# A change to a kernel

A Trainium2 kernel in raw Bass. Each change is traced through the code before it is run; then its result is given, and at the end why.

## The inputs

From the reference program:

~~~python
kernel_name = 'mk_gps_d1_gnn_r16_3d0857'
~~~

The reference program's inputs, by name, type and shape:

~~~text
x: float32 [3125, 256]
src: int32 [100000]
dst: int32 [100000]
edge_attr_3: float32 [100000, 3]
L0_gnn_W1: float32 [256, 259]
L0_gnn_b1: float32 [256]
L0_gnn_W2: float32 [256, 512]
L0_mix_Wq: float32 [4, 256, 256]
L0_mix_Wk: float32 [4, 256, 256]
L0_mix_Wv: float32 [4, 256, 256]
L0_mix_Wo: float32 [4, 256, 256]
L0_mix_bo: float32 [4, 256]
L0_mix_ln1_g: float32 [4, 256]
L0_mix_ln1_b: float32 [4, 256]
L0_mix_W1: float32 [4, 256, 1024]
L0_mix_b1: float32 [4, 1024]
L0_mix_W2: float32 [4, 1024, 256]
L0_mix_b2: float32 [4, 256]
L0_mix_ln2_g: float32 [4, 256]
L0_mix_ln2_b: float32 [4, 256]
L0_ffn_gate_w: float32 [256, 16]
L0_ffn_gate_b: float32 [16]
L0_ffn_w1: float32 [16, 256, 512]
L0_ffn_b1: float32 [16, 512]
L0_ffn_w2: float32 [16, 512, 256]
L0_ffn_b2: float32 [16, 256]
L0_ffn_gamma: float32 [256]
L0_ffn_beta: float32 [256]
~~~

## The kernel

This version passes the check below. Parts that the changes do not touch are left out, as marked.

~~~python
import concourse.bass as bass
from concourse import mybir
from contextlib import ExitStack
INPUTS = ['x', 'src', 'dst', 'edge_attr_3', 'L0_gnn_W1', 'L0_gnn_b1', 'L0_gnn_W2',
          'L0_mix_Wq', 'L0_mix_Wk', 'L0_mix_Wv', 'L0_mix_Wo', 'L0_mix_bo', 'L0_mix_ln1_g', 'L0_mix_ln1_b',
          'L0_mix_W1', 'L0_mix_b1', 'L0_mix_W2', 'L0_mix_b2', 'L0_mix_ln2_g', 'L0_mix_ln2_b',
          'L0_ffn_gate_w', 'L0_ffn_gate_b', 'L0_ffn_w1', 'L0_ffn_b1', 'L0_ffn_w2', 'L0_ffn_b2',
          'L0_ffn_gamma', 'L0_ffn_beta']
def build(nc, x, src, dst, edge_attr, gnn_W1, gnn_b1, gnn_W2,
          Wq, Wk, Wv, Wo, bo, ln1_g, ln1_b, W1, b1, W2, b2, ln2_g, ln2_b,
          gate_w, gate_b, ew1, eb1, ew2, eb2, gamma, beta, out):
    f32, f32r, bf16, i32 = mybir.dt.float32, mybir.dt.float32r, mybir.dt.bfloat16, mybir.dt.int32
    ALU, ACT, AX = mybir.AluOpType, mybir.ActivationFunctionType, mybir.AxisListType
    ds = bass.ds
    N, D = x.shape
    T = 125
    NT = N // T
    GT = 5
    NG = NT // GT
    KD = D // 128
    L = Wq.shape[0]
    H, DH = 8, D // 8
    FF = W1.shape[2]
    NF = FF // 128
    SCALE = DH ** -0.25
# ... lines 26 to 28 left out
    E = src.shape[0]
    ET = 125
    ST = 4
    SE = ST * ET
    NS = E // SE
    EP = 100
    EC = NS // EP
    NPAIR = NS + NT - 1
    PG = 2
    NEG = NPAIR // PG
    PQ = NPAIR // EC
    AC = EC * ST
    ROUNDS = -(-NS * NT // NPAIR)
    EA = 3
    NE, F = ew1.shape[0], ew1.shape[2]
# ... lines 44 to 50 stand in the diff
    P_d = dram("P_d", (N, D), f32)
    attr_d = dram("attr_d", (NPAIR, ST, 32, ET), bf16)
    brow_d = dram("brow_d", (2 * L, 3, D), bf16)
    slot_in = dram("slot_in", (MT * SL, D), f32)
    slot_out = dram("slot_out", (MT * SL, D), f32)
    with ExitStack() as ctx:
        def sb(name, shape, dt=f32):
            return ctx.enter_context(nc.sbuf_tensor(name, shape, dt))
        def pb(name, shape, dt=f32):
            return ctx.enter_context(nc.psum_tensor(name, shape, dt))
        def sem(name):
            return ctx.enter_context(nc.semaphore(name))
        X = sb("X", [T, NT * D])
        agg = sb("agg", [T, NT * D])
        ident = sb("ident", [128, 128])
# ... lines 66 to 73 left out
        W1_s = sb("W1_s", [128, KD, FF])
        W2_s = sb("W2_s", [128, NF, D])
# ... lines 76 to 86 left out
        TT = sb("TT", [128, KD, GT * T])
        QT = sb("QT", [128, KD, GT * T])
        V5 = sb("V5", [T, GT, KD, 129])
        eT = sb("eT", [128, KD, GT * T])
        hid = sb("hid", [128, NF, GT * T])
        M_s = sb("M_s", [128, KD, D])
# ... lines 93 to 119 left out
        G = sb("G", [ET, PG * ST, D])
# ... lines 121 to 136 left out
        bank = [pb(f"bank{i}", [128, 512]) for i in range(8)]
        edge_bank, sum_bank = (bank[1], bank[2]), bank[3]
        RING = [bank[4], bank[6], bank[7]]
        ROW = [bank[5], bank[0]]
        SC = hid[:, :, :].rearrange("p f n -> p (f n)")
        LG = sb("LG", [T, NT * NE])
        V5x = eT[:, :, :].rearrange("p k n -> p (k n)")
        dst_tiles = eT[0:EP, :, :].rearrange("p k n -> p (k n)")[:, 0:EC * SE].bitcast(i32)
        n_bc, lo_bc, junk = SC[0:PQ, 0:NS], SC[0:PQ, NS:2 * NS], SC[0:PQ, 2 * NS:3 * NS]
        spread = SC[0:EP, 3 * NS:3 * NS + 2 * EC * EP].rearrange("p (c q) -> p c q", q=EP)
        above = SC[0:EP, 4000:4000 + 2 * EC * (NT - 1)].rearrange("p (c b) -> p c b", b=NT - 1)
        src_rows = SC[0:PQ, 0:EC * SE]
# ... lines 149 to 158 stand in the diff
        hlb = sb("hlb", [EP, 2 * EC])
        rcnt = sb("rcnt", [1, 1])
        rjunk = sb("rjunk", [1, ROUNDS])
        gW1 = W1_s[:, :, 0:D + EA]
        gW2 = W2_s[:, 0:4, :].rearrange("p (k a) d -> p k (a d)", k=KD)
        w4 = sb("w4", [128, KD, 4])
        w4r = sb("w4r", [128, KD, 4])
# ... lines 166 to 193 left out
        ste = sb("ste", [T, NE])
        onee = sb("onee", [T, NT])
        ejf = sb("ejf", [1, MT])
        ej_row = sb("ej_row", [1, MT], i32)
        pos1f = sb("pos1f", [T, NT])
        pos2f = sb("pos2f", [T, NT])
        pos1 = sb("pos1", [T, NT], i32)
# ... lines 201 to 211 stand in the diff
        u5 = SC[0:T, 0:GT * D].rearrange("p (j d) -> p j d", d=D)
        zerob = yo[0]
        browf, browr = (xT[i][0:2 * L, :, :].rearrange("p k n -> p (k n)") for i in range(2))
        x_in = [sem(f"x_in{i}") for i in range(NG)]
        gw_in, par_in, dst_in, br_in, late_in = sem("gw_in"), sem("par_in"), sem("dst_in"), sem("br_in"), sem("late_in")
        consts, cdep, wparts_done, ws_done, wT_T, wT_cp = (sem(n) for n in ("consts", "cdep", "wparts_done", "ws_done", "wT_T", "wT_cp"))
        brp_done, brow_out, brow_z = sem("brp_done"), sem("brow_out"), sem("brow_z")
# ... lines 219 to 229 stand in the diff
        g_in = [sem(f"g_in{i}") for i in range(PG * ST)]
        at_in = [sem(f"at_in{i}") for i in range(PG)]
        settle_pool, settle_dve, settle_act, settle_pe = (sem(f"settle_{n}") for n in ("pool", "dve", "act", "pe"))
        lnc_done = sem("lnc_done")
        ring_full, ring_act, row_full, row_dve = (sem(n) for n in ("ring_full", "ring_act", "row_full", "row_dve"))
        hn_done = sem("hn_done")
        wA_in, wQ_in, wF_in = sem("wA_in"), sem("wQ_in"), sem("wF_in")
        a_stat, a_aggr, a_mv, a_std, a_rstd = (sem(n) for n in ("a_stat", "a_aggr", "a_mv", "a_std", "a_rstd"))
        b_stat, b_aggr, b_std, b_rstd = (sem(n) for n in ("b_stat", "b_aggr", "b_std", "b_rstd"))
        l_init, k_max, m_new, nb_done, cd_done, m_cp, corr_done = (sem(n) for n in (
            "l_init", "k_max", "m_new", "nb_done", "cd_done", "m_cp", "corr_done"))
        cn_done, rk_done = sem("cn_done"), sem("rk_done")
        q_max, q_exp, q_sum, q_rec, q_norm = (sem(n) for n in ("q_max", "q_exp", "q_sum", "q_rec", "q_norm"))
        c_in, c_agg, c_ss, c_nrm, c_rn, c_y, c_stat, c_aggr, c_std, c_rstd, c_zcp = (sem(n) for n in (
# ... lines 244 to 250 stand in the diff
        def tile(buf, t, n=1):
            return buf[:, ds(t * D, n * D)]
        RING_GA, RING_GB = 2 * GT + 4, 3 * GT + 2 * NF
        ROW_GA, ROW_GB = GT + 2, 3 * GT
        RING_A, RING_L = NT, NG * RING_GA + 1 + NG * RING_GB
        ROW_A, ROW_L = NT, NG * ROW_GA + KD + NG * ROW_GB
        RING_C, ROW_C = RING_A + L * RING_L, ROW_A + L * ROW_L
        RING_E, ROW_E = RING_C + 3 * NT, ROW_C + 2 * NT
# ... lines 259 to 277 left out
        def pe_edges(ge, group, s, first=False):
# ... lines 279 to 285 left out
        def act_edges(ge, s):
            for k in range(2):
                nc.scalar.wait_ge(z_done, ge * 2 + (k + 5))
                nc.scalar.activation(zr[:, s, k, :], z[:, k, :], ACT.Relu).then_inc(r_done, 1)
# ... lines 290 to 293 left out
        def dve_acc(ge, reg):
# ... lines 295 to 297 left out
            nc.vector.tensor_tensor(part, sum_bank[0:T, 0:D], part, ALU.add).then_inc(acc_done, 1)
# ... lines 299 to 305 left out
        def dve_edges(e, ge, group, s, first=False, last=False):
# ... lines 307 to 310 left out
            for k in range(2):
# ... lines 312 to 314 left out
                nc.vector.tensor_tensor(z[:, k, :], edge_bank[k][0:ET, :],
                                        G[:, ST * s + 2 * k:ST * s + 2 * k + 2, :].rearrange("p j d -> p (j d)"),
                                        ALU.add).then_inc(z_done, 1)
# ... lines 318 to 322 left out
        def pool_edges(r):
            def group(e, ge, s):
                nc.gpsimd.tensor_copy(stage[s][:, :], src_T[:, ds(e * (PG * ST), PG * ST)]).then_inc(st_ready, 1)
                v = nc.gpsimd.snap(ge + 1)
                nc.gpsimd.wait_ge(st_ready, v)
                nc.gpsimd.sem_inc(settle_pool, 1)
                for j in range(PG * ST):
                    if j % 2 == 0:
                        v = nc.gpsimd.snap(ge * (2 * PG) + (j // 2 + 1))
                        nc.gpsimd.wait_ge(z_done, v)
                        nc.gpsimd.sem_inc(settle_pool, 1)
# ... lines 334 to 341 stand in the diff
                    group(i * 2 + s, i * 2 + s + r * NEG, s)
        def sp_attr(ge, e, s, first=False):
            if not first:
                nc.sync.wait_ge(e_done, ge * 2 - 2)
            nc.sync.dma_start(aT[:, s, :], attr_flat[ds(e * 128, 128), :]).then_inc(at_in[s], 16)
        attr_flat = attr_d.rearrange("q i r e -> (q i r) e")
        def dve_tables_a(r):
            ts = [0]
            def step(ins):
                ts[0] += 1
                ins.then_inc(t_step, 1)
                nc.vector.wait_ge(t_step, r * (2 * EC + 2) + ts[0])
            if not isinstance(r, int):
                nc.vector.tensor_scalar(pid[:, :], pid[:, :], float(NPAIR), None, ALU.add).then_inc(pid_done, 1)
# ... lines 356 to 360 left out
            nc.vector.tensor_scalar(tile_i[:, :], tile_f[:, :], float(NS - 1), None, ALU.min).then_inc(t_idx, 1)
# ... lines 362 to 364 left out
            nc.vector.tensor_tensor(spread_b, ident[0:PQ, 0:PQ].unsqueeze(1).to_broadcast([PQ, EC, PQ]),
                                    blkc[:, :].unsqueeze(2).to_broadcast([PQ, EC, PQ]), ALU.mult).then_inc(t_cast, 1)
        def dve_tables_b(r):
            nc.vector.wait_ge(rows_in, r * (3 * EC * 16) + 3 * EC * 16)
            nc.vector.tensor_copy(src_rows, src_rows.bitcast(i32)).then_inc(t_cast, 1)
            nc.vector.tensor_tensor(dst_rows.rearrange("p (c e) -> p c e", e=SE),
                                    dst_rows.bitcast(i32).rearrange("p (c e) -> p c e", e=SE),
                                    blk125[:, :].unsqueeze(2).to_broadcast([PQ, EC, SE]), ALU.subtract).then_inc(t_cast, 1)
# ... lines 373 to 382 stand in the diff
                nc.vector.wait_ge(a_split, r * (4 * AC) + 4 * c + 2)
                nc.vector.tensor_copy(ax[:, 3:6, :], ar).then_inc(a_split, 1)
                nc.vector.wait_ge(a_split, r * (4 * AC) + 4 * c + 3)
                nc.vector.tensor_tensor(ax[:, 6:9, :], ar, ax[:, 3:6, :], ALU.subtract).then_inc(a_split, 1)
        def pool_tables_a(r):
            v = nc.gpsimd.snap(r + 1) if not isinstance(r, int) else r + 1
            nc.gpsimd.wait_ge(t_idx, v)
            nc.gpsimd.sem_inc(settle_pool, 1)
            for c in range(EC):
                for rows, table, w in ((src_rows.bitcast(i32), src.rearrange("(t e) -> t e", e=SE), SE),
                                       (dst_rows.bitcast(i32), dst.rearrange("(t e) -> t e", e=SE), SE),
# ... lines 394 to 412 stand in the diff
            nc.tensor.matmul(bank[6][0:1, 0:NPAIR], ones[0:PQ, 0:1], flat, start=True, stop=True).then_inc(t_T, 1)
            for b, rows in ((1, src_rows), (3, dst_rows)):
                nc.tensor.wait_ge(t_cast, r * 3 + 2 + b // 2)
                for c in range(AC):
                    ins = nc.tensor.transpose(bank[b + c // ST][0:ET, PQ * (c % ST):PQ * (c % ST) + PQ], rows[:, c * ET:(c + 1) * ET],
                                              ident[0:PQ, 0:PQ])
                ins.then_inc(t_T, 1)
        def act_tables(r):
            nc.scalar.wait_ge(t_T, r * 3 + 1)
            nc.scalar.activation(blk_row[0:1, :], bank[6][0:1, 0:NPAIR], ACT.Copy).then_inc(t_cp, 1)
            for n, (b, to) in enumerate(((1, src_T), (3, dst_T))):
                nc.scalar.wait_ge(t_T, r * 3 + 2 + n)
                for c in range(EC):
                    nc.scalar.activation(to[:, ST * PQ * c:ST * PQ * (c + 1)].rearrange("p (q i) -> p i q", i=ST),
                                         bank[b + c][0:ET, 0:ST * PQ].rearrange("p (i q) -> p i q", i=ST), ACT.Copy).then_inc(t_cp, 1)
# ... lines 428 to 437 stand in the diff
            with eng.If(rounds > 1):
                with eng.Fori(1, rounds) as r:
                    tables(r)
                    first(r)
                    if middle is not None:
                        with eng.Fori(1, NEG - 1) as e:
                            middle(e, r * NEG + e)
                    last(r)
        block = ctx.enter_context(nc.Block())
        @block.sync
        def _(sp):
# ... lines 449 to 452 left out
            sp.dma_start(dst_tiles.rearrange("p (c e) -> p c e", e=SE), dst.rearrange("(c p e) -> p c e", p=EP, e=SE)).then_inc(dst_in, 16)
# ... lines 454 to 473 left out
            sp.dma_start(gb_s[:, :], gate_b.unsqueeze(0).to_broadcast([T, NE])).then_inc(late_in, 16)
            sp.dma_start(gam_s[:, :], gamma.unsqueeze(0).to_broadcast([T, D])).then_inc(late_in, 16)
            sp.dma_start(bet_s[:, :], beta.unsqueeze(0).to_broadcast([T, D])).then_inc(late_in, 16)
            with sp.Fori(0, NG) as g:
                for j in range(GT):
                    sp.wait_ge(row_dve, g * GT + j + 2)
# ... lines 480 to 487 stand in the diff
            def load(dst_ap, src_ap, s):
                sp.dma_start(dst_ap, src_ap).then_inc(s, 16)
            def attr_group(group, e):
                for s in range(PG):
                    sp_attr(group * PG + s, e * PG + s, s)
            def weights_A(l):
                load(Wk_s[:, :, :], Wk[ds(l, 1)].rearrange("o (k p) d -> p (o k) d", p=128), wA_in)
                load(Wv_s[:, :, :], Wv[ds(l, 1)].rearrange("o (k p) d -> p (o k) d", p=128), wA_in)
# ... lines 496 to 506 left out
            with sp.Fori(0, L) as l:
                sp.wait_ge(cn_done, l + 1)
                weights_A(l)
                sp.wait_ge(row_full, l * ROW_L + ROW_A)
# ... lines 511 to 514 left out
            with sp.Fori(EG_LAST, NEG) as g:
                attr_group(g, g)
            more_rounds(sp, sp_tables, lambda r: attr_group(r * NEG, 0), lambda e, ge: attr_group(ge, e),
                        lambda r: attr_group(r * NEG + (NEG - 1), NEG - 1))
            with sp.Fori(0, NG) as g:
                sp.wait_ge(row_dve, g * (2 * GT) + ROW_C + 1)
                sp.dma_start(es[:, :, :], xn_d[ds(g * GT * T, GT * T), :].rearrange("(t p) d -> p t d", p=T)).then_inc(c_in, 16)
                sp.dma_start(qe[:, :, :], x[ds(g * GT * T, GT * T), :].rearrange("(t p) d -> p t d", p=T)).then_inc(c_in, 16)
            def store_tile(m, s):
# ... lines 524 to 549 stand in the diff
                    sp.dma_start(out[ds((g * GT + j) * T, T), :], u5[:, j, :]).then_inc(out_done, 16)
            sp.wait_ge(out_done, NT * 16 + 16)
        @block.gpsimd
        def _(pool):
            for t, v in ((ident, 0.0), (identb, 0.0), (headmask, 1.0), (tri, 1.0)):
                pool.memset(t[:, :], v).then_inc(cdep, 1)
            pool.memset(ones[:, :], 1.0).then_inc(consts, 1)
            pool.memset(onesb[:, :], 1.0).then_inc(consts, 1)
            pool.memset(epsc[:, :], EPS).then_inc(consts, 1)
            pool.memset(V5[:, :, :, 128:129], 1.0).then_inc(consts, 1)
# ... lines 560 to 570 left out
            pool.affine_select(out=hm, in_=hm, compare_op=ALU.is_ge, fill=0.0, base=DH - 1,
                               pattern=[[DH, 128 // DH], [0, DH]], channel_multiplier=-1).then_inc(consts, 1)
            pool.iota(iota_n[:, :], [[1, T]], base=0, channel_multiplier=0, allow_small_or_imprecise_dtypes=True).then_inc(consts, 1)
            pool.iota(iota_e[:, :], [[1, NE]], base=-NE, channel_multiplier=0, allow_small_or_imprecise_dtypes=True).then_inc(consts, 1)
            pool.iota(thr[:, :], [[T, NT - 1]], base=T, channel_multiplier=0, allow_small_or_imprecise_dtypes=True).then_inc(consts, 1)
            pool.iota(thr2[:, :], [[NPAIR, ROUNDS]], base=0, channel_multiplier=0, allow_small_or_imprecise_dtypes=True).then_inc(consts, 1)
            pool.iota(thr3[:, :], [[SL, NT]], base=0, channel_multiplier=0, allow_small_or_imprecise_dtypes=True).then_inc(consts, 1)
# ... lines 578 to 583 stand in the diff
            pool.memset(WS[:, :, :, :], 0.0).then_inc(cdep, 1)
            pool.wait_ge(cdep, 6)
            pool.wait_ge(wparts_done, 5)
            for q in range(4):
                for j in range(3):
                    for h in range(KD):
                        o = 32 * q + 9 * j
# ... lines 591 to 602 stand in the diff
            with pool.Fori(0, NG) as g:
                pool.tensor_copy(ps1[:, :], pos1[:, ds(g * GT, GT)]).then_inc(ps_cp, 1)
                pool.tensor_copy(ps2[:, :], pos2[:, ds(g * GT, GT)]).then_inc(ps_cp, 1)
                v = pool.snap(g * 2 + 2)
                pool.wait_ge(ps_cp, v)
                pool.sem_inc(settle_pool, 1)
                v = pool.snap(g + 1)
                pool.wait_ge(zs_cp, v)
                pool.sem_inc(settle_pool, 1)
# ... lines 612 to 617 left out
                pool.sem_inc(zs_free, 1)
            for s in range(2):
                pool.wait_ge(yo_out[s], MT // 2 * 16 + 16)
            with pool.Fori(0, NG) as g:
                v = pool.snap(g + 1)
                pool.wait_ge(f_rstd, v)
                pool.sem_inc(settle_pool, 1)
                pool.tensor_copy(ps1[:, :], pos1[:, ds(g * GT, GT)]).then_inc(fp_cp, 1)
                pool.tensor_copy(ps2[:, :], pos2[:, ds(g * GT, GT)]).then_inc(fp_cp, 1)
                v = pool.snap(g * 2 + 2)
                pool.wait_ge(fp_cp, v)
                pool.sem_inc(settle_pool, 1)
# ... lines 630 to 634 left out
        def _(act):
            act.sem_inc(ring_act, 1)
            act.sem_inc(xcopied, GT)
            act.wait_ge(wT_T, 1)
            act.activation(W1T[:, :, :].rearrange("p k d -> p (k d)"), bank[6][:, :], ACT.Copy).then_inc(wT_cp, 1)
            for i in range(2):
                act.wait_ge(wT_T, 2 + i)
                act.activation(W2T[:, 2 * i:2 * i + 2, :].rearrange("p k d -> p (k d)"), bank[7 if i == 0 else 5][:, :], ACT.Copy).then_inc(wT_cp, 1)
            def std(to, var, s):
                act.activation(to, var, ACT.Sqrt, bias=epsc[0:T, :]).then_inc(s, 1)
            def features(u, loc, j, gain, shift):
                act.wait_ge(ring_full, u + 1)
                for k in range(KD):
                    ins = act.activation(TT[:, k, j * T:(j + 1) * T], RING[loc % 3][:, 128 * k:128 * k + T], ACT.Identity,
                                         bias=shift(k), scale=gain(k))
                ins.then_inc(ring_act, 1)
            def copy_tile(u, loc, to, w, parts=128):
                act.wait_ge(ring_full, u + 1)
                act.activation(to, RING[loc % 3][0:parts, 0:256].rearrange("p (k n) -> p k n", k=KD)[:, :, 0:w], ACT.Copy).then_inc(ring_act, 1)
            act.wait_ge(consts, 16)
            with act.Fori(0, NG) as g:
                act.wait_ge(paggr, g * GT + GT)
                std(std5[:, :], mv5[:, :, 1], pstd)
                for j in range(GT):
                    act.wait_ge(hn_done, g * GT + j + 1)
                    act.sem_inc(settle_act, 1)
                    act.activation(tile(X, g * GT + j), hn[:, j, :], ACT.Copy).then_inc(xcopied, 1)
# ... lines 662 to 673 left out
            with act.Fori(0, L) as l:
# ... lines 675 to 689 left out
                with act.Fori(0, NG) as g:
                    eg = l * EG_L + g + (EG_FIRST + EG_A)
                    u0, q0 = l * RING_L + g * RING_GA + (RING_A + GT), l * (2 * NG) + g * 2
                    for pc, (a, b) in enumerate(PC):
                        act.wait_ge(cd_done, q0 + pc + 1)
                        act.activation(corr[:, pc, :], cdiff[:, pc, :], ACT.Exp).then_inc(corr_done, 1)
                        for h in range(KD):
                            act.activation(eT[:, h, a * T:b * T], RING[(2 * pc + h) % 3][:, 0:(b - a) * T], ACT.Exp,
                                           bias=nb[:, pc, h:h + 1], scale=SCALE).then_inc(ring_act, 1)
# ... lines 699 to 703 left out
                def q_softmax(r, n):
                    act.wait_ge(row_dve, r + GT + 1)
                    act.sem_inc(settle_act, 1)
# ... lines 707 to 712 left out
                def second(g, last=False):
# ... lines 714 to 723 left out
                    for f in range(NF):
                        for pc, (a, b) in enumerate(PC):
                            loc = 2 * GT + 2 * f + pc
                            act.wait_ge(ring_full, u0 + loc + 1)
                            act.activation(hid[:, f, a * T:b * T], RING[loc % 3][:, 0:(b - a) * T], ACT.Gelu,
                                           bias=b1c[:, f:f + 1]).then_inc(ring_act, 1)
# ... lines 730 to 744 left out
            with act.Fori(0, NG) as g:
# ... lines 746 to 749 left out
                for j in range(GT):
                    act.wait_ge(row_dve, g * (2 * GT) + j + (ROW_C + 2))
# ... lines 752 to 756 left out
                for j in range(GT):
                    act.wait_ge(hn_done, g * GT + (HN_C + j + 1))
                    copy_tile(pt0 + 2 * GT + j, 2 * GT + j, TT[:, :, j * T:(j + 1) * T], T)
                act.activation(tile(agg, g * GT, GT), hn[:, :, :].rearrange("p j d -> p (j d)"), ACT.Copy).then_inc(c_zcp, 1)
            act.wait_ge(r_mask, 1)
            act.activation(e21[:, :], e21[:, :], ACT.Exp).then_inc(r_exp, 1)
            act.wait_ge(c_zcp, NG)
            with act.Fori(0, NG) as g:
# ... lines 765 to 786 stand in the diff
        @block.tensor
        def _(pe):
            pe.sem_inc(s_done, 2)
            pe.sem_inc(cn_done, 1)
            pe.wait_ge(consts, 16)
            pe.wait_ge(gw_in, 48)
            for k in range(KD):
                for h in range(KD):
                    ins = pe.transpose(bank[6][:, 256 * k + 128 * h:256 * k + 128 * h + 128], gW1[:, h, 128 * k:128 * k + 128], ident[:, :])
# ... lines 796 to 804 left out
            pe.matmul(bank[1][0:PQ, 0:2 * NS], ones[0:EP, 0:PQ], flat, start=True, stop=True).then_inc(bc_ready, 1)
            def slot(u, loc):
                if loc == 0:
                    pe.wait_ge(ring_act, u + 1)
                elif loc >= 3:
                    pe.wait_ge(ring_act, u - 1)
                return RING[loc % 3]
            def row_slot(u, loc):
                pe.wait_ge(row_dve, u + 1 if loc == 0 else u)
                return ROW[loc % 2]
            def tile_T(u, loc, rows, parts=T):
                to = slot(u, loc)
                for k in range(KD):
                    ins = pe.transpose(to[:, 128 * k:128 * k + parts], rows[:, 128 * k:128 * k + 128], ident[0:parts, 0:parts])
                ins.then_inc(ring_full, 1)
            def row(u, loc, products, cols=D, parts=T):
                to = row_slot(u, loc)
                for i, (a, b) in enumerate(products):
                    ins = pe.matmul(to[0:parts, 0:cols], a, b, start=i == 0, stop=i == len(products) - 1)
                ins.then_inc(row_full, 1)
            pe.wait_ge(wT_cp, 3)
            with pe.Fori(0, NG) as g:
# ... lines 827 to 829 left out
                for j in range(GT):
                    pe.wait_ge(ring_act, g * GT + j + 2)
                    row(g * GT + j, j, [(TT[:, k, j * T:(j + 1) * T], W1T[:, k, :]) for k in range(KD)])
            pe.wait_ge(ws_done, 48)
            pe.wait_ge(row_dve, NT + 1)
# ... lines 835 to 840 left out
            pe.wait_ge(t_cp, 5)
# ... lines 842 to 849 left out
            with pe.Fori(0, L) as l:
# ... lines 851 to 858 left out
                with pe.Fori(0, NG) as g:
# ... lines 860 to 862 left out
                    for pc, (a, b) in enumerate(PC):
                        for h in range(KD):
                            loc = 2 * pc + h
                            pe.wait_ge(ring_act, u0 + 1)
                            to = slot(u0 + loc, loc)
# ... lines 868 to 874 left out
                    for pc, (a, b) in enumerate(PC):
                        for j in range(a, b):
                            loc = 4 + j
                            pe.wait_ge(ring_act, u0 + (2 * pc + 3))
                            to = slot(u0 + loc, loc)
# ... lines 880 to 883 left out
                    for pc, (a, b) in enumerate(PC):
                        to = row_slot(r0 + GT + pc, GT + pc)
# ... lines 886 to 901 left out
                to = slot(uM, 0)
# ... lines 903 to 913 left out
                def second(g, last=False):
# ... lines 915 to 923 left out
                    for j in range(GT):
                        pe.wait_ge(ring_act, u0 + j + 2)
# ... lines 926 to 930 left out
                    for f in range(NF):
                        for pc, (a, b) in enumerate(PC):
                            loc = 2 * GT + 2 * f + pc
                            pe.wait_ge(ring_act, u0 + GT + b + 1)
                            to = slot(u0 + loc, loc)
# ... lines 936 to 938 left out
                            ins.then_inc(ring_full, 1)
# ... lines 940 to 945 left out
                    pe.wait_ge(ring_act, u0 + (2 * GT + 2 * NF + 1))
# ... lines 947 to 956 left out
            def pe_first(r):
                pe.wait_ge(t_cp, r * 5 + 5)
                pe.sem_inc(settle_pe, 1)
# ... lines 960 to 965 left out
            with pe.Fori(0, NG) as g:
# ... lines 967 to 972 left out
                for j in range(GT):
                    pe.wait_ge(ring_act, pt0 + 2 * j + 3)
                    row(r0 + j, j, [(TT[:, k, j * T:(j + 1) * T], W2T[:, k, :]) for k in range(KD)]
                        + [(QT[:, k, j * T:(j + 1) * T], W2T[:, KD + k, :]) for k in range(KD)])
                for j in range(GT):
                    pe.wait_ge(hn_done, g * GT + (HN_C + j + 1))
                    tile_T(pt0 + 2 * GT + j, 2 * GT + j, hn[:, j, :])
                for j in range(GT):
                    pe.wait_ge(ring_act, pt0 + 2 * GT + j + 2)
                    row(r0 + GT + j, GT + j, [(TT[:, k, j * T:(j + 1) * T], gw_s[:, k, :]) for k in range(KD)], cols=NE)
            pe.wait_ge(r_mask, 2)
# ... lines 984 to 1018 stand in the diff
            dve.sem_inc(acc_done, 1)
            dve.sem_inc(lo_done, 2)
            dve.sem_inc(row_dve, 1)
            dve.sem_inc(f_rstd, 1)
            dve.sem_inc(out_done, 16)
            for i in range(2):
                dve.sem_inc(yo_out[i], 16)
            for j in range(GT):
                dve.sem_inc(p_out[j], 16)
# ... lines 1028 to 1041 left out
            dve.tensor_tensor(spread, ident[0:EP, 0:EP].unsqueeze(1).to_broadcast([EP, 2 * EC, EP]),
                              hlb[:, :].unsqueeze(2).to_broadcast([EP, 2 * EC, EP]), ALU.mult).then_inc(bc_ready, 1)
# ... lines 1044 to 1069 left out
            dve.tensor_copy(rounds_i[:, :], rcnt[:, :]).then_inc(rounds_done, 1)
# ... lines 1071 to 1074 left out
            def aggregate(s_stat, s_aggr, n, st, mv):
                for j in range(GT):
                    dve.wait_ge(s_stat, n + j + 1)
                    dve.sem_inc(settle_dve, 1)
# ... lines 1079 to 1117 left out
            with dve.Fori(0, L) as l:
# ... lines 1119 to 1132 left out
                def first(g, after):
# ... lines 1134 to 1264 left out
            with dve.Fori(0, NG) as g:
# ... lines 1266 to 1278 left out
                for j in range(GT):
                    dve.wait_ge(c_y, g * (2 * GT) + j + 1)
                    dve.tensor_tensor(tile(X, g * GT + j), HL[:, j, :], tile(X, g * GT + j), ALU.add).then_inc(c_y, 1)
# ... lines 1282 to 1289 left out
                for j in range(GT):
                    dve.wait_ge(row_full, r0 + GT + j + 1)
                    dve.tensor_tensor(LG[:, ds((g * GT + j) * NE, NE)], ROW[(GT + j) % 2][0:T, 0:NE], gb_s[:, :], ALU.add).then_inc(row_dve, 1)
# ... lines 1293 to 1298 left out
            dve.wait_ge(row_dve, ROW_E + 1)
# ... lines 1300 to 1312 left out
            dve.tensor_tensor(mask, sel1, sel2, ALU.add).then_inc(r_mask, 1)
# ... lines 1314 to 1328 left out
            then(dve.tensor_scalar(ste[:, :], ste[:, :], float(SL), None, ALU.mult))
            then(dve.tensor_tensor(slotp, tiles3(RING[0]), cumt, ALU.add))
            then(dve.tensor_tensor(slotp, slotp, tot, ALU.subtract))
            then(dve.tensor_tensor(slotp, slotp, per_expert(ste[:, :]), ALU.add))
            for sel, posf, pos in ((sel1, pos1f, pos1), (sel2, pos2f, pos2)):
                then(dve.tensor_tensor(rtmp, sel, slotp, ALU.mult))
                then(dve.tensor_reduce(posf[:, :], rtmp, AX.X, ALU.add))
                dve.tensor_copy(pos[:, :], posf[:, :]).then_inc(r_pos, 1)
            then(dve.tensor_tensor(ejc, ce[0:1, :].unsqueeze(1).to_broadcast([1, MT, NE]),
# ... lines 1338 to 1349 stand in the diff
                for j in range(GT):
                    dve.scalar_tensor_tensor(u5[:, j, :], es[:, j, :], w1t[:, ds(g * GT + j, 1)], tile(agg, g * GT + j), ALU.mult, ALU.add).then_inc(f_u, 1)
                for j in range(GT):
                    dve.wait_ge(f_u, g * (2 * GT) + j + 1)
                    dve.scalar_tensor_tensor(u5[:, j, :], qe[:, j, :], w2t[:, ds(g * GT + j, 1)], u5[:, j, :], ALU.mult, ALU.add).then_inc(f_u, 1)
                dve.wait_ge(f_u, g * (2 * GT) + 2 * GT)
# ... lines 1356 to 1360 left out
                for j in range(GT):
# ... lines 1362 to 1365 left out
                    dve.tensor_tensor(u5[:, j, :], u5[:, j, :], bet_s[:, :], ALU.add).then_inc(f_n, 1)
                    dve.wait_ge(f_n, g * (4 * GT) + 4 * j + 3)
                    dve.tensor_tensor(u5[:, j, :], u5[:, j, :], tile(X, g * GT + j), ALU.add).then_inc(f_n, 1)
# ... lines 1369 to 1382 left out
~~~

## The check

Each version is built for the chip and then run in the instruction-level simulator with its race detector on. The run must end, and the outputs must be finite and agree with the reference within bounds. A version can fail by a data race, a semaphore race, a deadlock, NaN or inf, wrong values, a read of memory that it has not written, or a refusal by the build. The simulator fills memory that was never written with NaN and refuses most reads of bytes that still belong to an earlier tile.

## Change 1, to the kernel above

~~~diff
--- before.py
+++ after.py
@@ -44,7 +44,7 @@
     NFE = F // 128
     SL = 128
     MT = (2 * N + NE * (SL - 1)) // SL
-    assert N == T * NT and E == SE * NS and NPAIR == PG * NEG == PQ * EC and MT % 2 == 0
+    assert N == T * NT and E == SE * NS and NPAIR == PG * NEG == PQ * EC and MT % 4 == 0
     def dram(name, shape, dt):
         return nc.dram_tensor(name, shape, dt, kind="Internal").ap()
     xn_d = dram("xn_d", (N, D), f32)
@@ -149,10 +149,11 @@
         dst_rows = SC[0:PQ, EC * SE:2 * EC * SE]
         attr_rows = SC[0:PQ, 2 * EC * SE:5 * EC * SE]
         spread_b = V5x[0:PQ, 0:EC * PQ].rearrange("p (c q) -> p c q", q=PQ)
-        ATS = [b.bitcast(bf16)[0:PQ, 0:32 * ET].rearrange("p (r e) -> p r e", e=ET)
-               for b in (G[:, :, :].rearrange("p j d -> p (j d)"), SC[:, 0:2 * EC * SE])]
+        ATS = [G[0:PQ, 3 * i:3 * i + 3, :].rearrange("p j d -> p (j d)").bitcast(bf16)[:, 0:9 * ET].rearrange("p (r e) -> p r e", e=ET)
+               for i in range(2)]
         AR = [qe[0:PQ, 2 * i:2 * i + 2, :].rearrange("p j d -> p (j d)")[:, 0:EA * ET].rearrange("p (a e) -> p a e", e=ET)
               for i in range(2)]
+        arest = M_s[0:PQ, :, :].rearrange("p k d -> p (k d)").bitcast(bf16)[:, 0:5 * ET].rearrange("p (r e) -> p r e", e=ET)
         thr = sb("thr", [EP, NT - 1])
         thr2 = sb("thr2", [1, ROUNDS])
         hl = sb("hl", [EP, 2 * EC])
@@ -201,11 +202,14 @@
         pos2 = sb("pos2", [T, NT], i32)
         ps1 = sb("ps1", [T, GT], i32)
         ps2 = sb("ps2", [T, GT], i32)
-        W1e = [W1_s[:, :, F * i:F * i + F] for i in range(2)]
-        W2e = [W2_s[:, NFE * i:NFE * i + NFE, :] for i in range(2)]
-        b1e = [sb(f"b1e{i}", [128, NFE]) for i in range(2)]
-        b2e = [sb(f"b2e{i}", [128, D]) for i in range(2)]
-        xs = [sb(f"xs{i}", [128, D]) for i in range(2)]
+        XB = 4
+        W1e = [W1_s[:, :, F * i:F * i + F] for i in range(2)] + [
+            SC[:, KD * F * i:KD * F * (i + 1)].rearrange("p (k f) -> p k f", f=F) for i in range(2)]
+        W2e = [W2_s[:, NFE * i:NFE * i + NFE, :] for i in range(2)] + [
+            SC[:, 2 * KD * F + NFE * D * i:2 * KD * F + NFE * D * (i + 1)].rearrange("p (c d) -> p c d", d=D) for i in range(2)]
+        b1e = [sb(f"b1e{i}", [128, NFE]) for i in range(XB)]
+        b2e = [sb(f"b2e{i}", [128, D])[:, :] for i in range(2)] + [eT[:, i, 0:D] for i in range(2)]
+        xs = [sb(f"xs{i}", [128, D])[:, :] for i in range(2)] + [TT[:, i, 0:D] for i in range(2)]
         xT = [sb(f"xT{i}", [128, KD, SL]) for i in range(2)]
         hT = [QT[:, i, 0:NFE * SL].rearrange("p (c n) -> p c n", n=SL) for i in range(2)]
         yo = [sb(f"yo{i}", [128, D]) for i in range(2)]
@@ -219,11 +223,11 @@
         pid_done, r_mask = sem("pid_done"), sem("r_mask")
         pstat, paggr, pstd, prstd, xcopied = (sem(n) for n in ("pstat", "paggr", "pstd", "prstd", "xcopied"))
         p_out = [sem(f"p_out{i}") for i in range(GT)]
-        xn_out, slots_zero = sem("xn_out"), sem("slots_zero")
+        xn_out, arest_out, slots_zero = sem("xn_out"), sem("arest_out"), sem("slots_zero")
         zmade = sem("zmade")
         base_step, bc_ready, bc_cp = sem("base_step"), sem("bc_ready"), sem("bc_cp")
-        t_step, t_idx, rows_in, t_cast, t_T, t_cp, a_split, a_dup, rounds_done = (sem(n) for n in (
-            "t_step", "t_idx", "rows_in", "t_cast", "t_T", "t_cp", "a_split", "a_dup", "rounds_done"))
+        t_step, t_idx, rows_in, t_cast, t_T, t_cp, a_split, rounds_done = (sem(n) for n in (
+            "t_step", "t_idx", "rows_in", "t_cast", "t_T", "t_cp", "a_split", "rounds_done"))
         a_out = [sem(f"a_out{i}") for i in range(2)]
         st_ready, e_done, z_done, r_done, lo_done, oh_done, s_done, acc_done = (sem(n) for n in (
             "st_ready", "e_done", "z_done", "r_done", "lo_done", "oh_done", "s_done", "acc_done"))
@@ -244,7 +248,7 @@
             "c_in", "c_agg", "c_ss", "c_nrm", "c_rn", "c_y", "c_stat", "c_aggr", "c_std", "c_rstd", "c_zcp"))
         r_step, r_exp, r_rank, r_pos, r_thr = (sem(n) for n in ("r_step", "r_exp", "r_rank", "r_pos", "r_thr"))
         zs_cp, zs_free, ps_cp, sc_out = sem("zs_cp"), sem("zs_free"), sem("ps_cp"), sem("sc_out")
-        xs_in, w1_in, w2_in = ([sem(f"{n}_in{i}") for i in range(2)] for n in ("xs", "w1", "w2"))
+        xs_in, w1_in, w2_in = ([sem(f"{n}_in{i}") for i in range(XB)] for n in ("xs", "w1", "w2"))
         yo_out = [sem(f"yo_out{i}") for i in range(2)]
         fi_in, f_u, f_stat, f_aggr, f_std, f_rstd, f_n, out_done, fp_cp = (sem(n) for n in (
             "fi_in", "f_u", "f_stat", "f_aggr", "f_std", "f_rstd", "f_n", "out_done", "fp_cp"))
@@ -334,8 +338,8 @@
                     nc.gpsimd.indirect_dma_start(G[:, j, :], None, P_d[:, :],
                                                  bass.IndirectOffsetOnAxis(ap=stage[s][:, j:j + 1], axis=0)).then_inc(g_in[j], 16)
             for i in range(2):
-                nc.gpsimd.wait_ge(a_out[i], r * (AC // 2 * 16) + AC // 2 * 16 if isinstance(r, int)
-                                  else nc.gpsimd.snap(r * (AC // 2 * 16) + AC // 2 * 16))
+                nc.gpsimd.wait_ge(a_out[i], r * (AC // 2 * 48) + AC // 2 * 48 if isinstance(r, int)
+                                  else nc.gpsimd.snap(r * (AC // 2 * 48) + AC // 2 * 48))
                 nc.gpsimd.sem_inc(settle_pool, 1)
             with nc.gpsimd.Fori(0, NEG // 2) as i:
                 for s in range(2):
@@ -373,10 +377,8 @@
             rows = attr_rows.rearrange("p (c e a) -> p c a e", e=ET, a=EA)
             for c in range(AC):
                 at, ax, ar = rows[:, c], ATS[c % 2], AR[c % 2]
-                if c == 1:
-                    nc.vector.wait_ge(t_T, r * 3 + 3)
                 if c >= 2:
-                    nc.vector.wait_ge(a_out[c % 2], r * (AC // 2 * 16) + 16 * (c // 2))
+                    nc.vector.wait_ge(a_out[c % 2], r * (AC // 2 * 48) + 48 * (c // 2))
                 nc.vector.tensor_copy(ax[:, 0:3, :], at).then_inc(a_split, 1)
                 nc.vector.wait_ge(a_split, r * (4 * AC) + 4 * c + 1)
                 nc.vector.tensor_tensor(ar, at, ax[:, 0:3, :], ALU.subtract).then_inc(a_split, 1)
@@ -394,19 +396,6 @@
                                        (attr_rows, edge_attr.rearrange("(t e) a -> t (e a)", e=SE), SE * EA)):
                     nc.gpsimd.indirect_dma_start(rows[:, c * w:(c + 1) * w], None, table,
                                                  bass.IndirectOffsetOnAxis(ap=tile_i[:, c:c + 1], axis=0)).then_inc(rows_in, 16)
-        def pool_tables_b(r):
-            v = nc.gpsimd.snap(r * 3 + 3) if not isinstance(r, int) else 3
-            nc.gpsimd.wait_ge(t_T, v)
-            nc.gpsimd.sem_inc(settle_pool, 1)
-            for i in range(2):
-                nc.gpsimd.memset(ATS[i][:, 27:30, :], 1.0).then_inc(a_dup, 1)
-                nc.gpsimd.memset(ATS[i][:, 30:32, :], 0.0).then_inc(a_dup, 1)
-            for c in range(AC):
-                v = nc.gpsimd.snap(r * (4 * AC) + 4 * c + 4) if not isinstance(r, int) else 4 * c + 4
-                nc.gpsimd.wait_ge(a_split, v)
-                nc.gpsimd.sem_inc(settle_pool, 1)
-                for i in (1, 2):
-                    nc.gpsimd.tensor_copy(ATS[c % 2][:, 9 * i:9 * i + 9, :], ATS[c % 2][:, 0:9, :]).then_inc(a_dup, 1)
         def pe_tables(r):
             nc.tensor.wait_ge(t_cast, r * 3 + 1)
             flat = spread_b.rearrange("p c q -> p (c q)")
@@ -428,10 +417,12 @@
         def sp_tables(r):
             by_tile = attr_d.rearrange("(c q) i r e -> c i q (r e)", q=PQ)
             for c in range(AC):
-                nc.sync.wait_ge(a_dup, r * (4 + 2 * AC) + 4 + 2 * (c + 1))
-                nc.sync.dma_start(by_tile[c // ST, c % ST], ATS[c % 2].rearrange("p r e -> p (r e)")).then_inc(a_out[c % 2], 16)
+                nc.sync.wait_ge(a_split, r * (4 * AC) + 4 * c + 4)
+                for i in range(3):
+                    nc.sync.dma_start(by_tile[c // ST, c % ST][:, 9 * i * ET:9 * (i + 1) * ET],
+                                      ATS[c % 2].rearrange("p r e -> p (r e)")).then_inc(a_out[c % 2], 16)
             for i in range(2):
-                nc.sync.wait_ge(a_out[i], r * (AC // 2 * 16) + AC // 2 * 16)
+                nc.sync.wait_ge(a_out[i], r * (AC // 2 * 48) + AC // 2 * 48)
         def more_rounds(eng, tables, first, middle, last):
             eng.wait_ge(rounds_done, 1)
             rounds = eng.value_load(rounds_i[0:1, 0:1], min_val=1, max_val=ROUNDS)
@@ -480,8 +471,13 @@
                     sp.dma_start(P_d[ds((g * GT + j) * T, T), :], es[:, j, :]).then_inc(p_out[j], 16)
             sp.wait_ge(xcopied, NT + GT)
             sp.dma_start(xn_d.rearrange("(t p) d -> p t d", p=T), X[:, :].rearrange("p (t d) -> p t d", d=D)).then_inc(xn_out, 16)
+            sp.wait_ge(zmade, 2)
+            for c in range(AC):
+                sp.dma_start(attr_d.rearrange("(c q) i r e -> c i q (r e)", q=PQ)[c // ST, c % ST][:, 27 * ET:32 * ET],
+                             arest[:, :, :].rearrange("p r e -> p (r e)")).then_inc(arest_out, 16)
             sp_tables(0)
-            sp.wait_ge(zmade, 1)
+            sp.wait_ge(arest_out, AC * 16)
+            sp.wait_ge(zmade, 3)
             for i in range(8):
                 sp.dma_start(slot_in.rearrange("(a i p) d -> i p a d", i=8, p=128)[i],
                              zerob[:, :].unsqueeze(1).to_broadcast([128, MT // 8, D])).then_inc(slots_zero, 16)
@@ -524,26 +520,24 @@
                 sp.dma_start(slot_out[ds(m * SL, SL), :], yo[s][:, :]).then_inc(yo_out[s], 16)
             def expert_tile(m, s, first=False):
                 ex = sp.value_load(ej_row[0:1, ds(m, 1)], min_val=0, max_val=NE - 1)
-                sp.wait_ge(ring_full, m * 2 + (RING_E - 3))
-                load(xs[s][:, :], slot_in[ds(m * SL, SL), :], xs_in[s])
-                sp.wait_ge(ring_act, m * 2 + (RING_E - 1))
+                if not first:
+                    sp.wait_ge(row_dve, m + (ROW_E + 2 - XB))
+                    store_tile(m - XB, s % 2)
+                load(xs[s], slot_in[ds(m * SL, SL), :], xs_in[s])
                 load(W1e[s], ew1[ds(ex, 1)].rearrange("o (k p) f -> p (o k) f", p=128), w1_in[s])
                 load(b1e[s][:, :], eb1[ds(ex, 1), :].rearrange("o (p c) -> p (o c)", c=NFE), w1_in[s])
-                sp.wait_ge(row_dve, m + ROW_E)
-                if not first:
-                    store_tile(m - 2, s)
                 load(W2e[s], ew2[ds(ex, 1)].rearrange("o (p c) d -> p (o c) d", c=NFE), w2_in[s])
-                load(b2e[s][:, :], eb2[ds(ex, 1), :].to_broadcast([128, D]), w2_in[s])
+                load(b2e[s], eb2[ds(ex, 1), :].to_broadcast([128, D]), w2_in[s])
             sp.wait_ge(r_pos, 3)
             sp.wait_ge(sc_out, 2 * NT * 16)
-            for s in range(2):
+            for s in range(XB):
                 expert_tile(s, s, first=True)
-            with sp.Fori(1, MT // 2) as i:
-                for s in range(2):
-                    expert_tile(i * 2 + s, s)
-            for s in range(2):
-                sp.wait_ge(row_dve, MT + s + ROW_E)
-                store_tile(MT - 2 + s, s)
+            with sp.Fori(1, MT // XB) as i:
+                for s in range(XB):
+                    expert_tile(i * XB + s, s)
+            for s in range(XB):
+                sp.wait_ge(row_dve, MT + (ROW_E + 2 - XB + s))
+                store_tile(MT - XB + s, s % 2)
             with sp.Fori(0, NG) as g:
                 for j in range(GT):
                     sp.wait_ge(f_n, g * (4 * GT) + 4 * j + 4)
@@ -578,6 +572,8 @@
             pool.iota(jt[:, :], [[1, MT]], base=0, channel_multiplier=0, allow_small_or_imprecise_dtypes=True).then_inc(consts, 1)
             pool.iota(pid[:, :], [[PQ, EC]], base=0, channel_multiplier=1, allow_small_or_imprecise_dtypes=True).then_inc(consts, 1)
             pool.memset(brow[:, :], 0.0).then_inc(brow_z, 1)
+            pool.memset(arest[:, 0:3, :], 1.0).then_inc(zmade, 1)
+            pool.memset(arest[:, 3:5, :], 0.0).then_inc(zmade, 1)
             pool.memset(zerob[:, :], 0.0).then_inc(zmade, 1)
             pool.memset(agg[:, :], 0.0).then_inc(consts, 1)
             pool_tables_a(0)
@@ -591,12 +587,11 @@
                         pool.tensor_copy(WS[:, h, q, o:o + 9].rearrange("p (i c) -> p i c", c=EA),
                                          wparts[:, j, h, 0:EA].unsqueeze(1).to_broadcast([128, 3, EA])).then_inc(ws_done, 1)
                         pool.tensor_copy(WS[:, h, q, 32 * q + 27 + j:32 * q + 28 + j], wparts[:, j, h, EA:EA + 1]).then_inc(ws_done, 1)
-            pool_tables_b(0)
             for j in range(GT):
                 pool.wait_ge(p_out[j], 16 * NG + 16)
             pool.wait_ge(t_cp, 5)
             pool_edges(0)
-            more_rounds(pool, lambda r: (pool_tables_a(r), pool_tables_b(r)), pool_edges, None, lambda r: None)
+            more_rounds(pool, pool_tables_a, pool_edges, None, lambda r: None)
             pool.wait_ge(r_pos, 2)
             pool.wait_ge(slots_zero, 8 * 16)
             pool.sem_inc(zs_free, 1)
@@ -765,22 +760,26 @@
                 act.wait_ge(zs_free, g + 1)
                 act.sem_inc(settle_act, 1)
                 act.activation(hn[:, :, :].rearrange("p j d -> p (j d)"), tile(agg, g * GT, GT), ACT.Copy).then_inc(zs_cp, 1)
-            def slots_T(m, s, loc):
-                copy_tile(m * 2 + RING_E, loc, xT[s][:, :, :], SL)
-            def hidden(m, s, loc):
-                act.wait_ge(ring_full, m * 2 + (RING_E + 2))
+            def slots_T(u, s):
+                act.wait_ge(ring_full, u + 1)
+                act.activation(xT[s][:, :, :], RING[0][:, 0:KD * SL].rearrange("p (k n) -> p k n", k=KD), ACT.Copy).then_inc(ring_act, 1)
+            def hidden(u, s):
+                act.wait_ge(ring_full, u + 1)
                 for c in range(NFE):
-                    ins = act.activation(hT[s][:, c, :], RING[loc % 3][:, c * SL:(c + 1) * SL], ACT.Relu, bias=b1e[s][:, c:c + 1])
+                    ins = act.activation(hT[s % 2][:, c, :], RING[1 + s % 2][:, c * SL:(c + 1) * SL], ACT.Relu, bias=b1e[s][:, c:c + 1])
                 ins.then_inc(ring_act, 1)
-            slots_T(0, 0, 0)
-            hidden(0, 0, 1)
-            slots_T(1, 1, 2)
-            with act.Fori(0, MT // 2 - 1) as i:
-                hidden(i * 2 + 1, 1, 0)
-                slots_T(i * 2 + 2, 0, 1)
-                hidden(i * 2 + 2, 0, 2)
-                slots_T(i * 2 + 3, 1, 3)
-            hidden(MT - 1, 1, 0)
+            def expert_tile(m, s, last=False):
+                u = m * 2 + (RING_E + 1)
+                if not last:
+                    slots_T(u, (s + 1) % 2)
+                hidden(u + (0 if last else 1), s)
+            slots_T(RING_E, 0)
+            expert_tile(0, 0)
+            with act.Fori(0, MT // XB - 1) as i:
+                for t in range(XB):
+                    expert_tile(i * XB + (1 + t), (1 + t) % XB)
+            for m in range(MT - XB + 1, MT):
+                expert_tile(m, m % XB, last=m == MT - 1)
             with act.Fori(0, NG) as g:
                 act.wait_ge(f_aggr, g * GT + GT)
                 std(std5b[:, :], mv5b[:, :, 1], f_std)
@@ -984,35 +983,45 @@
             flat = mask.rearrange("p t e -> p (t e)")
             pe.matmul(RING[0][0:T, 0:NT * NE], tri[:, :], flat, start=True, stop=True).then_inc(r_rank, 1)
             pe.matmul(RING[1][0:T, 0:NT * NE], ones[0:T, 0:T], flat, start=True, stop=True).then_inc(r_rank, 1)
-            def slots_T(m, mi, s, loc):
+            def slots_T(mi, s):
                 pe.wait_ge(xs_in[s], mi * 16 + 16)
-                tile_T(m * 2 + RING_E, loc, xs[s][:, :], parts=128)
-            def up(m, mi, s, loc):
+                for k in range(KD):
+                    ins = pe.transpose(RING[0][:, SL * k:SL * (k + 1)], xs[s][:, 128 * k:128 * k + 128], ident[:, :])
+                ins.then_inc(ring_full, 1)
+            def up(mi, s):
                 pe.wait_ge(w1_in[s], mi * 32 + 32)
-                pe.wait_ge(ring_act, m * 2 + (RING_E + 2))
-                to = slot(m * 2 + (RING_E + 1), loc)
                 for c in range(NFE):
                     for k in range(KD):
-                        ins = pe.matmul(to[:, c * SL:(c + 1) * SL], W1e[s][:, k, c::NFE], xT[s][:, k, :], start=k == 0, stop=k == KD - 1)
+                        ins = pe.matmul(RING[1 + s % 2][:, c * SL:(c + 1) * SL], W1e[s][:, k, c::NFE], xT[s % 2][:, k, :],
+                                        start=k == 0, stop=k == KD - 1)
                 ins.then_inc(ring_full, 1)
             def down(m, mi, s):
                 pe.wait_ge(w2_in[s], mi * 32 + 32)
-                pe.wait_ge(ring_act, m * 2 + (RING_E + 3))
-                row(m + ROW_E, s, [(hT[s][:, c, :], W2e[s][:, c, :]) for c in range(NFE)], parts=128)
+                pe.wait_ge(row_dve, m + ROW_E)
+                for c in range(NFE):
+                    ins = pe.matmul(ROW[s % 2][:, 0:D], hT[s % 2][:, c, :], W2e[s][:, c, :], start=c == 0, stop=c == NFE - 1)
+                ins.then_inc(row_full, 1)
+            def expert_tile(m, mi, s, first=False, last=False):
+                u = m * 2 + (RING_E + 1)
+                pe.wait_ge(ring_act, u + 1 if first else u)
+                if not last:
+                    slots_T(mi + (s + 1) // XB, (s + 1) % XB)
+                up(mi, s)
+                if not first:
+                    pe.wait_ge(ring_act, u + 1)
+                    down(m - 1, mi - (s == 0), (s - 1) % XB)
             pe.wait_ge(r_pos, 1)
-            slots_T(0, 0, 0, 0)
-            up(0, 0, 0, 1)
-            slots_T(1, 0, 1, 2)
-            with pe.Fori(0, MT // 2 - 1) as i:
-                up(i * 2 + 1, i, 1, 0)
-                slots_T(i * 2 + 2, i + 1, 0, 1)
-                down(i * 2, i, 0)
-                up(i * 2 + 2, i + 1, 0, 2)
-                slots_T(i * 2 + 3, i + 1, 1, 3)
-                down(i * 2 + 1, i, 1)
-            up(MT - 1, MT // 2 - 1, 1, 0)
-            down(MT - 2, MT // 2 - 1, 0)
-            down(MT - 1, MT // 2 - 1, 1)
+            pe.wait_ge(ring_act, RING_E + 1)
+            slots_T(0, 0)
+            expert_tile(0, 0, 0, first=True)
+            with pe.Fori(0, MT // XB - 1) as i:
+                for t in range(XB):
+                    s = (1 + t) % XB
+                    expert_tile(i * XB + (1 + t), i + (1 + t) // XB, s)
+            for m in range(MT - XB + 1, MT):
+                expert_tile(m, m // XB, m % XB, last=m == MT - 1)
+            pe.wait_ge(ring_act, 2 * MT + RING_E + 1)
+            down(MT - 1, (MT - 1) // XB, (MT - 1) % XB)
         @block.vector
         def _(dve):
             dve.sem_inc(z_done, 4)
@@ -1338,12 +1347,12 @@
                                    jt[0:1, :].unsqueeze(2).to_broadcast([1, MT, NE]), ALU.is_le))
             then(dve.tensor_reduce(ejf[:, :], ejc, AX.X, ALU.add))
             dve.tensor_scalar(ej_row[:, :], ejf[:, :], float(NE - 1), None, ALU.min).then_inc(r_pos, 1)
-            with dve.Fori(0, MT // 2) as i:
-                for s in range(2):
-                    dve.wait_ge(row_full, i * 2 + (s + ROW_E + 1))
+            with dve.Fori(0, MT // XB) as i:
+                for s in range(XB):
+                    dve.wait_ge(row_full, i * XB + (s + ROW_E + 1))
                     dve.wait_ge(w2_in[s], i * 32 + 32)
-                    dve.wait_ge(yo_out[s], i * 16 + 16)
-                    dve.tensor_tensor(yo[s][:, :], ROW[s][:, 0:D], b2e[s][:, :], ALU.add).then_inc(row_dve, 1)
+                    dve.wait_ge(yo_out[s % 2], i * (XB // 2 * 16) + (s // 2 * 16 + 16))
+                    dve.tensor_tensor(yo[s % 2][:, :], ROW[s % 2][:, 0:D], b2e[s], ALU.add).then_inc(row_dve, 1)
             with dve.Fori(0, NG) as g:
                 dve.wait_ge(fi_in, g * (2 * GT * 16) + 2 * GT * 16)
                 dve.wait_ge(out_done, g * (GT * 16) + 16)
~~~

### Trace

1. The diff, hunk by hunk.
 - The assert becomes `MT % 4 == 0`.
 - `ATS` moves into two three-row parts of `G`, 9 rows each. `arest` is a bf16 view of `M_s`.
 - `XB = 4`: W1e/W2e slots 2 and 3 lie in `SC`, b2e 2–3 in `eT`, xs 2–3 in `TT`. `b1e` grows to four.
 - Semaphores: `arest_out` is added, `a_dup` is dropped, and `xs_in`, `w1_in`, `w2_in` become four each.
 - `a_out` counts 48 per tile in Pool, DVE and SP. The DVE `t_T` wait and `pool_tables_b` go.
 - SP writes rows 27–31 of `attr_d` once from `arest`, and rows 0–26 by three DMAs per tile.
 - The expert loops on SP, ACT, PE and DVE are rewritten over RING, ROW, xT, hT and yo.

2. Sizes. `bank[b + c]` on bases 1 and 3 gives EC = 2, so NS = 200 and AC = 8. `attr_rows` ends at 5*EC*SE = 5000 floats, which fits `SC` of NF*625 with NF = 8. Even NEG and PQ ≤ 125 are consistent with NT = 25, NPAIR = 224, PQ = 112. Is MT % 4 certain? The existing `"(a i p) d -> i p a d", i=8, p=128` already needs MT divisible by 8 (NE = 16 gives 64). The assert holds.

3. Views. `G[0:PQ, 3*i:3*i+3, :]` is 768 floats, or 1536 bf16, and 9*125 = 1125 fit; rows 0–5 of 8 are used. `arest` needs 625 of 1024 bf16. With F = 512, NFE = 4, `SC` slots end at 2048 + 2048 = 4096 of 5000. `eT[:, i, 0:D]` and `TT[:, i, 0:D]` are 256 of 625. New SBUF is two small b1e tensors. Semaphores grow by a net six.

4. Does every row of `attr_d` get written? The three DMAs put the nine rows at 0–8, 9–17 and 18–26. `arest[:, 0:3]` is 1.0 and `arest[:, 3:5]` is 0.0, going to rows 27–29 and 30–31, the same values as the removed memsets. Eight `arest` DMAs cover all (c, i). They persist into later rounds, since no later DMA touches rows 27–31.

5. Is `arest` written before it is read, and free before `M_s` is reused? SP has `sp.wait_ge(zmade, 2)` after Pool's first two increments; the third comes from `zerob`, later on the same queue, and its wait is now 3. The Trainium skill (PSUM page) calls the GpSimd queue strict FIFO. SP then waits `arest_out, AC * 16` before `weights_A`, which loads Wk and Wv for layer 0. A layer's `M_s` depends on those weights. Pool's memsets depend on nothing SP does afterwards, so there is no cycle. Other uses of `M_s` are in lines left out.

6. Is `a_split` enough for SP? The fourth DVE op of tile c brings it to 4c+4, and `ax` rows 0–8 are then all written. At c = 0 the wait is 4, at c = 7 it is 32. For c = 2 DVE waits `a_out[0]` ≥ 48, exactly the three DMAs of tile 0; for c = 7 `a_out[1]` ≥ 144, tiles 1, 3, 5. Nothing further is in flight on that semaphore, because tile c's own DMAs come after `a_split`. The DMA page warns about partial counts; here the waits take the whole total.

7. The dropped DVE wait on `t_T` kept `ATS[1]` off `src_rows` while PE read them. `ATS[1]` is now in `G`, so it closes. `G` is later gathered into by Pool, but only after both `a_out` reach 192 = 4*48, so the DMAs out of `G` have landed.

8. What else did `pool_tables_b` order? It made Pool wait for `t_T`, so that a later round's gathers into `src_rows` followed PE's transposes. In a later round `t_idx` comes from DVE after its edge work, which follows PE edges, which follow PE's transposes. Old `G` readers are DVE, in its edge work and tables, and SP's `a_out` DMAs, which Pool waits for before its gathers. Round 0 still has `pool.wait_ge(t_cp, 5)`. The printed `pool_edges` has no `t_cp` wait for r ≥ 1 before or after the change, so that point is not introduced here.

9. First loads into new slots. SP waits `r_pos, 3` and the scatters. `TT` was last read by the gate rows, whose `row_full` DVE waited on before routing. `eT` and `SC` belonged to attention, MLP and edges, and `SC` to `HL` too, all earlier. Router temporaries in lines left out would be finished by `r_pos` 3, unless read later. Does the removal of SP's `ring_full` and `ring_act` waits expose W1e or xs? For reuse, tile m waits `row_dve` ≥ m + ROW_E - 2. The base is ROW_E+1 and tile k ends at ROW_E+2+k, so tile m-4 is done: its transpose, up, bias, down and b2e read.

10. PE and ACT counts. Start: `ring_act` = RING_E+1. ACT's slots_T(0) gives RING_E+2. PE tile 0 waits u+1 = RING_E+2, then transposes tile 1 into RING[0] and does up(0) into RING[1]. Tile m waits u = RING_E+2m+1, reached by slots_T(m); hidden(m-2) ended at RING_E+2m, so RING[1+m%2] is free. Then u+1 = RING_E+2m+2 is hidden(m-1), needed by down(m-1). Last: tile 63 has u = RING_E+127, with hidden waiting `ring_full` ≥ u+1, which up(63) supplies; the final wait is 2*64+RING_E+1, reached after hidden(63). Correct.

11. xT and hT overwrite. ACT's slots_T(m+1) waits for PE's transpose m+1, issued after up(m-1), the old xT reader. hidden(m) waits for up(m), after down(m-2). The Trainium skill (TensorE page) states matmuls start and complete in program order, so the increments carry these.

12. Loop indices. With 15 trips, t = 0..3 gives m = 1..60, then 61–63. `mi = i + (1+t)//4`; for m = 4, s = 0, mi = 1, down uses tile 3 with mi 0 and slot 3; slots_T uses slot 1, mi 1. At m = 3 slots_T uses slot 0, mi 1. `mi - (s == 0)` subtracts a Python bool, which acts as an integer.

13. ROW and yo. down(m) waits `row_dve` ≥ m + ROW_E, tile m-2. DVE tile m = 4i+s waits `yo_out[s%2]` ≥ 32i + 16*(s//2) + 16 = 16*(m//2)+16, all earlier stores of that parity. m = 2 needs store 0, issued by SP's tile 4 once row 0 is done; SP's tile 4 needs nothing from tile 2. No cycle. The tail stores wait for tiles 60–63. Pool's total of MT//2 stores per parity still matches.

14. `u5` overlays W1e[2] and W1e[3]: DVE reaches it after down(63), past every up. This closes.

15. No fault follows from the printed lines. The riskiest new access is the weight load into `SC` and the reuse of slot s, closed by `sp.wait_ge(r_pos, 3)` and `sp.wait_ge(row_dve, m + (ROW_E + 2 - XB))`. A pass is forecast, with unseen aliases of `M_s` or `SC` as the residue.

Verdict before the run: it passes the check (chance of passing: 85 in 100).

### Result

The version passed the check.

## Why change 1 passed

A near version failed with a data race:

~~~text
PsumBankConflict: PSUM bank conflict (core 0): PE WRITE(bank4) and the earlier Activation READ(bank4) both use PSUM bank 4, partitions 0-31, and nothing orders them: the earlier instruction is Activation instruction #1930 and engine PE is only synchronized with Activation instructions through #1929.
Prior Instruction I-2559 : ACT Activation wait:S[ring_full]>=1005 out=[dt.float32@xT0_set:[[256, 128], [1, 256]]] in=[dt.float32@bank4_set:[[512, 128], [1, 256]], 0, 1, 0] func=ActivationFunctionType.Copy  update:S[ring_act]++1
[cut]
~~~

From that version to this one:

~~~diff
--- before.py
+++ after.py
@@ -154,5 +154,5 @@
         AR = [qe[0:PQ, 2 * i:2 * i + 2, :].rearrange("p j d -> p (j d)")[:, 0:EA * ET].rearrange("p (a e) -> p a e", e=ET)
               for i in range(2)]
-        arest = V5[0:PQ, :, :, :].rearrange("p j k n -> p (j k n)").bitcast(bf16)[:, 0:5 * ET].rearrange("p (r e) -> p r e", e=ET)
+        arest = M_s[0:PQ, :, :].rearrange("p k d -> p (k d)").bitcast(bf16)[:, 0:5 * ET].rearrange("p (r e) -> p r e", e=ET)
         thr = sb("thr", [EP, NT - 1])
         thr2 = sb("thr2", [1, ROUNDS])
@@ -984,11 +984,10 @@
             pe.matmul(RING[0][0:T, 0:NT * NE], tri[:, :], flat, start=True, stop=True).then_inc(r_rank, 1)
             pe.matmul(RING[1][0:T, 0:NT * NE], ones[0:T, 0:T], flat, start=True, stop=True).then_inc(r_rank, 1)
-            def slots_T(u, mi, s):
+            def slots_T(mi, s):
                 pe.wait_ge(xs_in[s], mi * 16 + 16)
-                pe.wait_ge(ring_act, u if isinstance(u, int) and u == RING_E else u)
                 for k in range(KD):
                     ins = pe.transpose(RING[0][:, SL * k:SL * (k + 1)], xs[s][:, 128 * k:128 * k + 128], ident[:, :])
                 ins.then_inc(ring_full, 1)
-            def up(u, mi, s):
+            def up(mi, s):
                 pe.wait_ge(w1_in[s], mi * 32 + 32)
                 for c in range(NFE):
@@ -1005,13 +1004,14 @@
             def expert_tile(m, mi, s, first=False, last=False):
                 u = m * 2 + (RING_E + 1)
-                pe.wait_ge(ring_act, u)
+                pe.wait_ge(ring_act, u + 1 if first else u)
                 if not last:
-                    slots_T(u, mi + (s + 1) // XB, (s + 1) % XB)
-                up(u + 1, mi, s)
+                    slots_T(mi + (s + 1) // XB, (s + 1) % XB)
+                up(mi, s)
                 if not first:
-                    pe.wait_ge(ring_act, u + 1 if last else u + 1)
+                    pe.wait_ge(ring_act, u + 1)
                     down(m - 1, mi - (s == 0), (s - 1) % XB)
             pe.wait_ge(r_pos, 1)
-            slots_T(RING_E, 0, 0)
+            pe.wait_ge(ring_act, RING_E + 1)
+            slots_T(0, 0)
             expert_tile(0, 0, 0, first=True)
             with pe.Fori(0, MT // XB - 1) as i:
~~~

The easiest place to break is PE's first expert tile. `act.sem_inc(ring_act, 1)` starts the count at 1, so after all earlier ring uses it stands at RING_E+1. ACT's `slots_T(RING_E, 0)` then copies RING[0] (bank 4) into xT[0] and raises it to RING_E+2.

Later tiles fit `u = m * 2 + (RING_E + 1)`, because copy m ends at RING_E+2m+1 for m ≥ 1. Tile 0 is the exception: its copy ends one higher, and `pe.wait_ge(ring_act, u + 1 if first else u)` asks for RING_E+2.

The near version waited only `u` = RING_E+1 there, both in `expert_tile` and again in `slots_T`. That value is met before the copy, so tile 1's transpose could write bank 4 under ACT's read. The message names this pair: bank4 read into xT0, with `wait:S[ring_full]>=1005`. This gives RING_E = 1004, and PE is synchronized only through #1929, one short of the reader #1930. By the same wait, `up` could likely have read xT[0] early; no run shows that separately.

The deciding rule, that two engines may not touch one bank and quadrant unordered, comes from the message; the PSUM skill page agrees. The later reuse of RING[0] is kept by the tile's `u` wait, so dropping the wait inside `slots_T` loses nothing.

On a chip. No chip run of this version is shown, and a pass in the simulator leaves that open.

The trace in hindsight. The forecast was right. Step 10 decided it: it separates "PE tile 0 waits u+1 = RING_E+2" from the general wait RING_E+2m+1, the difference in the near version that the message reports. The diff also moves `arest` from `V5` to `M_s` and raises the first transpose's wait from RING_E to RING_E+1; the message names neither. Recounted, hidden(m-1) ends at RING_E+2m+2, and the final RING_E+129 equals RING_E+1 plus 128 ACT increments. Step 15 ranked slot reuse as the riskiest access rather than this wait.

Step 5 rested on left-out lines for `M_s`, and step 9 partly on left-out router lines; the pass settles both for the simulated run. Step 8's missing `t_cp` wait in later rounds remains in the passing version; no output shown tells whether a second round ran, so it stays open.

To carry over. When a software-pipelined loop's wait formula is applied to its prologue tile, count the semaphore by hand for that tile: here the first copy ended one above the general formula, and only the `first` case covered it.
